# A change to a kernel

A Trainium2 kernel in raw Bass. Each change is traced through the code before it is run; then its result is given, and at the end why.

## The inputs

From the reference program:

~~~python
kernel_name = 'mk_sandwich_d1_jaxref_r4_83e46d'
_drawn_inputs = setup_inputs
def setup_inputs(seed: int=0):
    np.random.seed(seed)
    _w = jnp.asarray
    def _L0_attn_setup():
        import jax, jax.numpy as jnp
        import numpy as np
        D_MODEL = 256
        NUM_HEADS = 16
        HEAD_DIM = D_MODEL // NUM_HEADS
        key = jax.random.key(seed)
        ks = jax.random.split(key, 5)
        B, S = (1, 1024)
        scale = 0.02
        return {'x': jax.random.normal(ks[0], (B, S, D_MODEL), dtype=jnp.float32), 'w_q': jax.random.normal(ks[1], (D_MODEL, D_MODEL), dtype=jnp.float32) * scale, 'w_k': jax.random.normal(ks[2], (D_MODEL, D_MODEL), dtype=jnp.float32) * scale, 'w_v': jax.random.normal(ks[3], (D_MODEL, D_MODEL), dtype=jnp.float32) * scale, 'w_o': jax.random.normal(ks[4], (D_MODEL, D_MODEL), dtype=jnp.float32) * scale}
    _L0_attn_in = _L0_attn_setup()
    def _L0_ffn_setup():
        import jax, jax.numpy as jnp
        import numpy as np
        DIM = 256
        def _reference_tuple_inner(x, W_r, W_k, W_v, mu_r, mu_k):
            B, T, C = x.shape
            x_prev = jnp.concatenate([jnp.zeros((B, 1, C), x.dtype), x[:, :-1, :]], axis=1)
            xr = mu_r * x + (1.0 - mu_r) * x_prev
            xk = mu_k * x + (1.0 - mu_k) * x_prev
            r = jax.nn.sigmoid(jnp.einsum('btc,dc->btd', xr, W_r))
            k = jnp.einsum('btc,dc->btd', xk, W_k)
            k_act = jnp.square(jax.nn.relu(k))
            out = r * jnp.einsum('btc,dc->btd', k_act, W_v)
            new_state = x[:, -1, :]
            return (out, new_state)
        key = jax.random.key(seed)
        ks = jax.random.split(key, 6)
        B, T, C = (8, 512, DIM)
        x = jax.random.normal(ks[0], (B, T, C), dtype=jnp.float32)
        s = 1.0 / np.sqrt(C)
        W_r = jax.random.uniform(ks[1], (C, C), jnp.float32, -s, s)
        W_k = jax.random.uniform(ks[2], (C, C), jnp.float32, -s, s)
        W_v = jax.random.uniform(ks[3], (C, C), jnp.float32, -s, s)
        mu_r = jax.random.uniform(ks[4], (C,), jnp.float32)
        mu_k = jax.random.uniform(ks[5], (C,), jnp.float32)
        return {'x': x, 'W_r': W_r, 'W_k': W_k, 'W_v': W_v, 'mu_r': mu_r, 'mu_k': mu_k}
    _L0_ffn_in = _L0_ffn_setup()
    _d = {'L0_attn_x': _L0_attn_in['x'], 'L0_attn_w_q': _L0_attn_in['w_q'], 'L0_attn_w_k': _L0_attn_in['w_k'], 'L0_attn_w_v': _L0_attn_in['w_v'], 'L0_attn_w_o': _L0_attn_in['w_o'], 'L0_ffn_W_r': _L0_ffn_in['W_r'], 'L0_ffn_W_k': _L0_ffn_in['W_k'], 'L0_ffn_W_v': _L0_ffn_in['W_v'], 'L0_ffn_mu_r': _L0_ffn_in['mu_r'], 'L0_ffn_mu_k': _L0_ffn_in['mu_k']}
    _x0 = _d['L0_attn_x']
    _d['L0_attn_x'] = jax.random.normal(jax.random.fold_in(jax.random.key(seed), 1), (8, 1024, 256), dtype=_x0.dtype)
    del _x0
    return _d
def setup_inputs(seed=0):
    import zlib
    import numpy as np
    out = dict(_drawn_inputs(seed))
    spreads = {}
    factors = {}
    for name, (base, spread) in spreads.items():
        noise = np.random.default_rng([zlib.crc32(name.encode()), seed]).standard_normal(out[name].shape)
        drawn = base * np.exp(spread * noise) if base else spread * noise
        out[name] = jnp.asarray(drawn.astype(out[name].dtype))
    for name, factor in factors.items():
        out[name] = (out[name] * factor).astype(out[name].dtype)
    return out
~~~

## The kernel

This version passes the check below. Parts that the changes do not touch are left out, as marked.

~~~python
from contextlib import ExitStack
import concourse.bass as bass
import numpy as np
from concourse import mybir
F32 = mybir.dt.float32
F32R = mybir.dt.float32r
BF16 = mybir.dt.bfloat16
I32 = mybir.dt.int32
ALU = mybir.AluOpType
ACT = mybir.ActivationFunctionType
AX = mybir.AxisListType
B, S, D, H = 8, 1024, 256, 16
EPS = 1e-5
SCALE = 0.25
RANGE = 40.0
ONES2 = float(np.array([0x3F803F80], np.uint32).view(np.float32)[0])
Q_RUNS = ((0, 0, 3), (3, 0, 2), (5, 0, 1))
K_RUNS = ((0, 0, 2), (2, 0, 2), (4, 0, 1), (5, 2, 1))
W_NAMES = ("wq", "wk", "wv", "wo", "wkf", "wvf")
class Engine:
    def __init__(self, sem):
        self.sem, self.n, self.queue = sem, 0, []
    def op(self, fn, *waits):
        self.n += 1
        self.queue.append((fn, waits, self.sem, 1))
        return (self.sem, self.n)
    def last(self):
        return (self.sem, self.n)
    def quiet(self, fn, *waits):
        self.queue.append((fn, waits, None, 0))
    def dma(self, fn, counter, *waits):
        counter[1] += 16
        self.queue.append((fn, waits, counter[0], 16))
        return (counter[0], counter[1])
def sandwich_kernel(nc, x, wpack, consts, out):
    with ExitStack() as ctx:
        def sb(name, shape, dt=F32):
            return ctx.enter_context(nc.sbuf_tensor(name, shape, dt))
        def sem(name):
            return ctx.enter_context(nc.semaphore(name))
        WH = sb("WH", [128, 6, 2, 256], F32R)
        WL = sb("WL", [128, 6, 2, 256], F32R)
        WR = sb("WR", [128, 2, 256])
# ... lines 44 to 49 left out
        xB = [sb(f"xB{i}", [128, 4, 256]) for i in range(2)]
        xnT = [sb(f"xnT{i}", [128, 2, 1024], F32R) for i in range(2)]
        A = sb("A", [128, 1024])
        Bf = [sb(f"B{i}", [128, 1024], F32R) for i in range(2)]
        C = [sb(f"C{i}", [128, 1024], F32R) for i in range(2)]
        Z = sb("Z", [128, 2, 516])
        CC = sb("CC", [128, 4, 256])
        On = [sb(f"On{i}", [128, 512]) for i in range(2)]
        parts = [[sb(f"p{i}{j}", [128, 512], BF16) for j in range(3)] for i in range(2)]
        scratch = [sb(f"scratch{i}", [128, 512]) for i in range(3)]
        QS = [sb(f"QS{i}", [99, 4, 1024], BF16) for i in range(4)]
        KS = [sb(f"KS{i}", [99, 4, 1024], BF16) for i in range(4)]
        PT = [sb(f"PT{i}", [128, 4, 512]) for i in range(2)]
        V = [sb(f"V{i}", [128, 8, 16, 17]) for i in range(2)]
        st = sb("st", [128, 8, 6])
        mv = sb("mv", [128, 8, 2])
# ... lines 66 to 76 left out
        PS = [ctx.enter_context(nc.psum_tensor(f"S{i}", [128, 2, 512], F32)) for i in range(2)]
        PO = [ctx.enter_context(nc.psum_tensor(f"O{i}", [128, 512], F32)) for i in range(2)]
        PM = [ctx.enter_context(nc.psum_tensor(f"M{i}", [128, 512], F32)) for i in range(2)]
        pe, act, dve, pool = (Engine(sem(f"s_{n}")) for n in ("pe", "act", "dve", "pool"))
        sp = Engine(None)
        s_const = [sem("s_const"), 0]
        s_w = [sem("s_w"), 0]
        s_xa = [[sem(f"s_xa{i}"), 0] for i in range(2)]
        s_xb = [[sem(f"s_xb{i}"), 0] for i in range(2)]
        s_out = [[sem(f"s_out{i}"), 0] for i in range(2)]
        s_qk = [[sem(f"s_qk{i}"), 0] for i in range(4)]
        s_scr = [[sem(f"s_scr{i}"), 0] for i in range(2)]
        scr = nc.dram_tensor("scr", [2, 16, 3, 16, 1024], BF16, kind="Internal").ap()
        stored, scr_read = {}, {}
        g_pe, g_dve, g_sp = sem("g_pe"), sem("g_dve"), sem("g_sp")
        state = {"xA_read": None, "qk_read": None, "ln1": [None, None]}
        x_here = {}
        def load_xa(b):
            for g in range(2):
                x_here[b, g] = sp.dma(lambda e, g=g: e.dma_start(
                    xA[:, 4 * g:4 * g + 4, :], x[b, g * 512:g * 512 + 512, :].rearrange("(t p) c -> p t c", p=128)),
                    s_xa[g], state["xA_read"])
        load_xa(0)
        sp.dma(lambda e: e.dma_start(ident[:, :], consts[:, 0:128]), s_const)
        sp.dma(lambda e: e.dma_start(mask[:, :], consts[:, 128:256]), s_const)
        sp.dma(lambda e: e.dma_start(mu[:, :], wpack[:, 3584:3588]), s_const)
        c_here = sp.dma(lambda e: e.dma_start(WR[:, :, :].rearrange("p b c -> p (b c)"), wpack[:, 3072:3584]),
                        s_const)
        stage = [PT[0][:, :, :].rearrange("p a b -> p (a b)"), PT[1][:, :, :].rearrange("p a b -> p (a b)")]
        w_here = sp.dma(lambda e: e.dma_start(stage[0][:, 0:2048], wpack[:, 0:2048]), s_w)
        w_here = sp.dma(lambda e: e.dma_start(stage[1][:, 0:1024], wpack[:, 2048:3072]), s_w)
        pool.op(lambda e: e.memset(ones[:, :], 1.0))
        half_set = pool.op(lambda e: e.memset(half[:, :], -0.5))
        rows_set = {}
        def shift_rows(i):
            t = pool.op(lambda e: e.memset(KS[i][96:99, :, :].bitcast(F32), ONES2), pool.last())
            rows_set[i] = pool.op(lambda e: e.memset(QS[i][96:99, :, :].bitcast(F32), 0.0), t)
        for i in range(2):
            v_ones = dve.op(lambda e, i=i: e.memset(V[i][:, :, :, 16:17], 1.0))
        for i in range(2):
            po_set = dve.op(lambda e, i=i: e.memset(PO[i][:, :], 1.0))
        misc_free = [[], []]
        turn = [0]
        def misc():
            k = turn[0] % 2
            turn[0] += 1
            return k, PM[k], misc_free[k]
        scratch_free = [[], [], []]
        lent = [0]
        def borrow():
            k = lent[0] % 3
            lent[0] += 1
            return k, scratch[k], scratch_free[k]
        def products(o, lhs, rhs, c, first):
            for n, (i, j) in enumerate(((0, 0), (0, 1), (1, 0))):
                fn = lambda e, i=i, j=j, n=n: e.matmul(o, lhs(i), rhs(j), start=(c == 0 and n == 0),
                                                       stop=(c == 1 and n == 2))
                if c == 1 and n == 2:
                    return pe.op(fn)
                pe.quiet(fn, *(first if n == 0 else ()))
            return None
        def weight(name, c, cols=slice(0, 256)):
            n = W_NAMES.index(name)
            return lambda i: (WH, WL)[i][:, n, c, cols]
        v_ready = {}
        v_read = {}
        qk_ready = {}
        quad_done = {}
        part_read = [[], []]
        xnt_ready = {}
        def ln1(b):
            for g in range(2):
                ts = range(4 * g, 4 * g + 4)
                toks = [dve.op(lambda e, t=t: e.bn_stats(st[:, t, :], xA[:, t, :]), x_here[b, g]) for t in ts]
                for t, k in zip(ts, toks):
                    d = dve.op(lambda e, t=t: e.bn_aggr(mv[:, t, :], st[:, t, :]), k)
                cols = slice(4 * g, 4 * g + 4)
                p = pool.op(lambda e, cols=cols: e.tensor_scalar(ve[:, cols], mv[:, cols, 1], EPS, None, ALU.add),
                            d)
                r = pool.op(lambda e, cols=cols: e.tensor_tensor(rs1[:, cols], ve[:, cols], half[:, cols],
                                                                 ALU.pow), p, half_set)
                for t in ts:
                    d = dve.op(lambda e, t=t: e.tensor_scalar(xA[:, t, :], xA[:, t, :], mv[:, t, 0:1],
                                                              rs1[:, t:t + 1], ALU.subtract, ALU.mult), r, d)
                state["ln1"][g] = d
        def p_turn(b, c, g):
            def run():
                k, m, free = misc()
                for t in range(4):
                    fn = lambda e, t=t: e.transpose(m[:, t * 128:t * 128 + 128],
                                                    xA[:, 4 * g + t, c * 128:c * 128 + 128], ident[:, :])
                    if t < 3:
                        pe.quiet(fn, state["ln1"][g], c_here, *free)
                    else:
                        p = pe.op(fn)
                cols = slice(g * 512, g * 512 + 512)
                d = dve.op(lambda e: e.tensor_copy(xnT[0][:, c, cols], m[:, :]), p, state["qk_read"])
                d = dve.op(lambda e: e.tensor_tensor(xnT[1][:, c, cols], m[:, :], xnT[0][:, c, cols].bitcast(F32),
                                                     ALU.subtract), d)
                misc_free[k] = [d]
                xnt_ready[b, c, g] = d
                state["xA_read"] = p
            return run
        def p_qk(b, i, mt, n):
            def run():
                k, m, free = misc()
                cols = slice(n * 512, n * 512 + 512)
                for c in range(2):
                    p = products(m[:, :], weight(("wq", "wk")[i], c, slice(mt * 128, mt * 128 + 128)),
                                 lambda j, c=c: xnT[j][:, c, cols], c,
                                 (xnt_ready[b, 0, n], xnt_ready[b, 1, n], split_w, *free))
                state["qk_read"] = p
                s, r, s_free = borrow()
                u = (2 * n + i) % 2
                hi, mid, lo = parts[u]
                d = dve.op(lambda e: e.tensor_copy(hi[:, :], m[:, :]), p, *part_read[u])
                d = dve.op(lambda e: e.tensor_tensor(r[:, :], m[:, :], hi[:, :], ALU.subtract), d, *s_free)
                misc_free[k] = [d]
                d = dve.op(lambda e: e.tensor_copy(mid[:, :], r[:, :]), d)
                q = pool.op(lambda e: e.tensor_tensor(lo[:, :], r[:, :], mid[:, :], ALU.subtract), d,
                            rows_set[3])
                scratch_free[s] = [q]
                for j in range(3):
                    tok = sp.dma(lambda e, j=j: e.dma_start(scr[i, 8 * mt:8 * mt + 8, j, :, cols],
                                                            parts[u][j][:, :]), s_scr[u],
                                 d, q, *scr_read.get(mt, []))
                part_read[u] = [tok]
                stored.setdefault((b, mt), {})[u] = tok
            return run
        def p_v(b, g):
            def run():
                k, m, free = misc()
                for t in range(2):
                    for c in range(2):
                        rows = slice((2 * g + t) * 128, (2 * g + t) * 128 + 128)
                        p = products(m[:, t * 256:t * 256 + 256], lambda i, c=c, rows=rows: xnT[i][:, c, rows],
                                     weight("wv", c), c, (xnt_ready[b, 0, g // 2], xnt_ready[b, 1, g // 2],
                                                          split_w, *free))
                d = dve.op(lambda e: e.tensor_copy(
                    V[b % 2][:, 2 * g:2 * g + 2, :, 0:16],
                    m[:, :].rearrange("p (t h r) -> p t h r", t=2, h=16)), p, v_read.get(b - 2), v_ones)
                misc_free[k] = [d]
                v_ready[b, g] = d
                state["qk_read"] = p
            return run
        def spread(b, qd):
            waits = [*stored[b, qd // 2].values(), quad_done.get((b - 1, qd))]
            for i, (dst, runs) in enumerate(((QS, Q_RUNS), (KS, K_RUNS))):
                for slot, j, n in runs:
                    tok = sp.dma(lambda e, i=i, dst=dst, slot=slot, j=j, n=n: e.dma_start(
                        dst[qd][16 * slot:16 * (slot + n), :, :],
                        scr[i, 4 * qd:4 * qd + 4, j:j + n, :, :].rearrange("h j r n -> (j r) h n")),
                        s_qk[qd], *waits)
            qk_ready[b, qd] = tok
            scr_read[qd // 2] = (scr_read.get(qd // 2, []) + [tok])[-2:]
        C32 = sb("C32", [32, 3, 128], BF16)
        R32 = sb("R32", [32, 2, 128])
        g_d2 = sem("g_d2")
        rows_ready = {}
        gen = [0]
        last_exp = {}
        def maxima(b, qd):
# ... lines 239 to 259 left out
            def on_dve(e):
# ... lines 261 to 266 left out
                if n:
                    e.wait_ge(g_sp, 48 * n)
                e.tensor_scalar(tmp[:, 0, :], PS[0][0:32, 0, 0:128], -1.0, None, ALU.mult).then_inc(g_dve, 1)
                e.wait_ge(g_dve, 36 * n + 33)
                e.tensor_copy(rows[:, 0, :], tmp[:, 0, :]).then_inc(g_dve, 1)
# ... lines 272 to 279 left out
            def on_sp(e):
                e.wait_ge(g_d2, n + 1)
                e.wait_ge(rows_set[qd][0], rows_set[qd][1])
                for t in range(3):
                    e.dma_start(QS[qd][96 + t:97 + t, :, :].rearrange("a j (q n) -> a (j q) n", n=128),
                                rows[:, t, :]).then_inc(g_sp, 16)
# ... lines 286 to 293 left out
        def scores(i):
            b, qd, hf, kt = steps[i]
            if kt == 0 and (b, qd) not in rows_ready:
                rows_ready[b, qd] = True
                maxima(b, qd)
            for p in range(2):
                waits = [qk_ready[b, qd], rows_set[qd]]
                if (i - 1, p) in exp_of:
                    waits.append(exp_of[i - 1, p])
                for a in range(2):
                    j = 2 * p + a
                    fn = lambda e, p=p, a=a, j=j: e.matmul(
                        PS[p][:, a, :], KS[qd][0:99, j, kt * 128:kt * 128 + 128],
                        QS[qd][0:99, j, hf * 512:hf * 512 + 512], start=True, stop=True)
                    if a == 0:
                        pe.quiet(fn, *waits)
                    else:
                        s_of[i, p] = pe.op(fn)
                e_fn = lambda e, p=p: e.activation(PT[i % 2][:, 2 * p:2 * p + 2, :], PS[p][:, :, :], ACT.Exp,
                                                   scale=SCALE)
                exp_of[i, p] = act.op(e_fn, s_of[i, p], pv_of.get(i - 2), *stage_read)
                last_exp[p] = exp_of[i, p]
        def values(i):
            b, qd, hf, kt = steps[i]
            g = i // 8
            waits = [exp_of[i, 0], exp_of[i, 1], v_ready[b, kt // 2]]
            if kt == 0:
                waits.append(acc_free[g % 2])
            for j in range(4):
                fn = lambda e, j=j: e.matmul(PO[g % 2][32 * j:32 * j + 17, :], V[b % 2][:, kt, 4 * qd + j, :],
                                             PT[i % 2][:, j, :], start=(kt == 0), stop=(kt == 7))
                if j < 3:
                    pe.quiet(fn, *waits)
                    waits = []
                else:
                    pv_of[i] = pe.op(fn)
# ... lines 330 to 337 left out
        tk = {}
        def load_xb(u):
            b, hf = u // 2, u % 2
            xb_ready[u] = sp.dma(lambda e: e.dma_start(
                xB[hf][:, :, :], x[b, hf * 512:hf * 512 + 512, :].rearrange("(t p) c -> p t c", p=128)),
                s_xb[hf], out_done[hf])
        def o_turn(u, qd):
            def run():
                g = 4 * u + qd
                k, m, free = misc()
                for t in range(4):
                    fn = lambda e, t=t: e.transpose(m[:, t * 128:t * 128 + 128],
                                                    On[g % 2][:, t * 128:t * 128 + 128], ident[:, :])
                    if t < 3:
                        pe.quiet(fn, on_ready[g], *free)
                    else:
                        p = pe.op(fn)
                on_read[g] = p
                s = g % 2
                d = dve.op(lambda e: e.reciprocal(rec[:, s, :],
                                                  m[:, :].rearrange("p (h r) -> p h r", r=32)[:, :, 16]), p)
                heads = m[:, :].rearrange("p (t j r) -> p t j r", t=4, j=4)[:, :, :, 0:16]
                over = rec[:, s, :].rearrange("p (t j) -> p t j", t=4).unsqueeze(3).to_broadcast([128, 4, 4, 16])
                dst = CC[:, :, 64 * qd:64 * qd + 64].rearrange("p t (j r) -> p t j r", j=4)
                d = dve.op(lambda e: e.tensor_tensor(dst, heads, over, ALU.mult), d, tk.get("CC_read"))
                misc_free[k] = [d]
                tk["cc"] = d
            return run
        def turn_half(src, c, ready):
            k, m, free = misc()
            for t in range(4):
                fn = lambda e, t=t: e.transpose(m[:, t * 128:t * 128 + 128],
                                                src[:, t, c * 128:c * 128 + 128], ident[:, :])
                if t < 3:
                    pe.quiet(fn, ready, *free)
                else:
                    p = pe.op(fn)
            return k, m, p
        At = A[:, :].rearrange("p (t c) -> p t c", t=4)
        def o_ct(u, c):
            def run():
                k, m, p = turn_half(CC, c, tk["cc"])
                tk["CC_read"] = p
                cols = slice(c * 512, c * 512 + 512)
                d = dve.op(lambda e: e.tensor_copy(Bf[0][:, cols], m[:, :]), p, tk.get("B_read"))
                d = dve.op(lambda e: e.tensor_tensor(Bf[1][:, cols], m[:, :], Bf[0][:, cols].bitcast(F32),
                                                     ALU.subtract), d)
                misc_free[k] = [d]
                tk["cT"] = d
            return run
        def token_major(lhs, name, g, ready):
            k, m, free = misc()
            for t in range(2):
                for c in range(2):
                    cols = slice(c * 512 + (2 * g + t) * 128, c * 512 + (2 * g + t) * 128 + 128)
                    p = products(m[:, t * 256:t * 256 + 256], lambda i, cols=cols: lhs[i][:, cols],
                                 weight(name, c), c, (ready, *free))
            return k, m, p
        def norm_stats(g, src, *ready):
            toks = [dve.op(lambda e, t=t: e.bn_stats(sth[:, 2 * g + t, :], src(t)), *ready) for t in range(2)]
            for t in range(2):
                d = dve.op(lambda e, t=t: e.bn_aggr(mvh[:, 2 * g + t, :], sth[:, 2 * g + t, :]), toks[t])
            ts = slice(2 * g, 2 * g + 2)
            p = pool.op(lambda e: e.tensor_scalar(veh[:, ts], mvh[:, ts, 1], EPS, None, ALU.add), d)
            r = pool.op(lambda e: e.tensor_tensor(rsh[:, ts], veh[:, ts], half[:, 0:2], ALU.pow), p)
            return r, d
        def normed(n, dst, src, *waits):
            return dve.op(lambda e: e.tensor_scalar(dst, src, mvh[:, n, 0:1], rsh[:, n:n + 1],
                                                    ALU.subtract, ALU.mult), *waits)
        def o_y(u, g):
            def run():
                hf = u % 2
                k, m, p = token_major(Bf, "wo", g, tk["cT"])
                tk["B_read"] = p
                r, d0 = norm_stats(g, lambda t: m[:, t * 256:t * 256 + 256], p)
                for t in range(2):
                    d = normed(2 * g + t, At[:, 2 * g + t, :], m[:, t * 256:t * 256 + 256], r, d0,
                               tk.get("A_free"))
                misc_free[k] = [d]
                ts = slice(2 * g, 2 * g + 2)
                tk["x1", g] = pool.op(lambda e: e.tensor_tensor(xB[hf][:, ts, :], xB[hf][:, ts, :], At[:, ts, :],
                                                                ALU.add), d, xb_ready[u])
            return run
        def o_x(u, g):
            def run():
                hf = u % 2
                r, d0 = norm_stats(g, lambda t: xB[hf][:, 2 * g + t, :], tk["x1", g])
                for t in range(2):
                    n = 2 * g + t
                    d = normed(n, At[:, n, :], xB[hf][:, n, :], r, d0)
                tk["xn2"] = d
            return run
        def o_z(u, c):
            def run():
                k, m, p = turn_half(At, c, tk["xn2"])
                tk["A_read"] = p
                d = dve.op(lambda e: e.tensor_copy(Z[:, c, 1:513], m[:, :]), p, tk.get("Z_read"))
                misc_free[k] = [d]
                if u % 2 == 0:
                    d0 = dve.op(lambda e: e.memset(Z[:, c, 0:1], 0.0), tk.get("Z_read"))
                else:
                    d0 = dve.op(lambda e: e.tensor_copy(Z[:, c, 0:1], carry[:, c:c + 1]), tk["carry", c])
                tk["carry", c] = dve.op(lambda e: e.tensor_copy(carry[:, c:c + 1], Z[:, c, 512:513]), d, d0)
                tk["z", c] = [d, d0]
            return run
        def o_mix(u, c):
            def run():
                z, zp = Z[:, c, 1:513], Z[:, c, 0:512]
                cols = slice(c * 512, c * 512 + 512)
                k1, diff, f1 = borrow()
                d = dve.op(lambda e: e.tensor_tensor(diff[:, :], z, zp, ALU.subtract), *tk["z", c], *f1)
                tk["xr"] = dve.op(lambda e: e.scalar_tensor_tensor(
                    out=A[:, cols], in0=diff[:, :], scalar=mu[:, c:c + 1], in1=zp,
                    op0=ALU.mult, op1=ALU.add), d, tk["A_read"], c_here)
                k = dve.op(lambda e: e.scalar_tensor_tensor(
                    out=diff[:, :], in0=diff[:, :], scalar=mu[:, 2 + c:3 + c], in1=zp,
                    op0=ALU.mult, op1=ALU.add), tk["xr"])
                tk["mixed"] = k
                d = dve.op(lambda e: e.tensor_copy(C[0][:, cols], diff[:, :]), k, tk.get("C_read"))
                d = dve.op(lambda e: e.tensor_tensor(C[1][:, cols], diff[:, :], C[0][:, cols].bitcast(F32),
                                                     ALU.subtract), d)
                scratch_free[k1] = [d]
                tk["xk"] = d
            return run
        def o_k(u, mt):
            def run():
                k, m, free = misc()
                for c in range(2):
                    p = products(m[:, :], weight("wkf", c, slice(mt * 128, mt * 128 + 128)),
                                 lambda j, c=c: C[j][:, c * 512:c * 512 + 512], c, (tk["xk"], *free))
                tk["C_read"] = p
                cols = slice(mt * 512, mt * 512 + 512)
                k1, r, f1 = borrow()
                d = dve.op(lambda e: e.tensor_scalar(r[:, :], m[:, :], 0.0, None, ALU.max), p, *f1)
                misc_free[k] = [d]
                q = pool.op(lambda e: e.tensor_tensor(r[:, :], r[:, :], r[:, :], ALU.mult), d)
                tk["sq", mt] = (k1, r, q)
            return run
        def o_act(u, mt):
            def run():
                k1, r, q = tk["sq", mt]
                cols = slice(mt * 512, mt * 512 + 512)
                d = dve.op(lambda e: e.tensor_copy(Bf[0][:, cols], r[:, :]), q, tk["B_read"])
                d = dve.op(lambda e: e.tensor_tensor(Bf[1][:, cols], r[:, :], Bf[0][:, cols].bitcast(F32),
                                                     ALU.subtract), d)
                scratch_free[k1] = [d]
                tk["kact"] = d
            return run
        sig_all = Z[:, :, :].rearrange("p a b -> p (a b)")
        def o_r(u, g):
            def run():
                k, m, free = misc()
                for t in range(2):
                    for c in range(2):
                        fn = lambda e, t=t, c=c: e.matmul(
                            m[:, t * 256:t * 256 + 256],
                            A[:, c * 512 + (2 * g + t) * 128:c * 512 + (2 * g + t) * 128 + 128], WR[:, c, :],
                            start=(c == 0), stop=(c == 1))
                        if t * c == 0:
                            pe.quiet(fn, tk["xr"], *free)
                        else:
                            p = pe.op(fn)
                tk["xr_read"] = p
                a = act.op(lambda e: e.activation(sig_all[:, g * 512:g * 512 + 512], m[:, :], ACT.Exp, scale=-1.0),
                           p, tk["mixed"], tk["carry", 0], tk["carry", 1])
                misc_free[k] = [a]
                tk["eg", g] = a
            return run
        def o_sig(u, g):
            def run():
                sg = sig_all[:, g * 512:g * 512 + 512]
                d = dve.op(lambda e: e.tensor_scalar(sg, sg, 1.0, None, ALU.add), tk["eg", g])
                tk["sig", g] = dve.op(lambda e: e.reciprocal(sg, sg), d)
            return run
        def o_v(u, g):
            def run():
                k, m, p = token_major(Bf, "wvf", g, tk["kact"])
                tk["B_read"] = p
                cols = slice(g * 512, g * 512 + 512)
                d = dve.op(lambda e: e.tensor_tensor(A[:, cols], m[:, :], sig_all[:, cols], ALU.mult), p,
                           tk["sig", g], tk["xr_read"])
                misc_free[k] = [d]
                tk["Z_read"] = d
                tk["f", g] = d
            return run
        def o_out(u, g):
            def run():
                b, hf = u // 2, u % 2
                r, d0 = norm_stats(g, lambda t: At[:, 2 * g + t, :], tk["f", g])
                for t in range(2):
                    n = 2 * g + t
                    d = normed(n, At[:, n, :], At[:, n, :], r, d0)
                ts = slice(2 * g, 2 * g + 2)
                q = pool.op(lambda e: e.tensor_tensor(xB[hf][:, ts, :], xB[hf][:, ts, :], At[:, ts, :], ALU.add),
                            d)
                tk["A_free"] = q
                if g == 1:
                    out_done[hf] = sp.dma(lambda e: e.dma_start(
                        out[b, hf * 512:hf * 512 + 512, :].rearrange("(t p) c -> p t c", p=128),
                        xB[hf][:, :, :]), s_out[hf], q)
            return run
        HALF = """P0 Oot3 P1 P2 Oct0 Oct1 P3 Oy0 Oy1 Ox0 Not0+Ox1 P4 P5 Oz0 Oz1+Omix0 Omix1 P6 Ok0 Not1
            Ok1+Oact0 Or0+Oact1 Or1 P7+Osig0 Osig1 . Ov0 Not2+Oout0 Ov1 Oout1 . . ."""
        FIRST = """B0 B1 B2 B3 . . . . . . Not0 P0 P1 P2 P3 . P4 . Not1 P5 . P6 . P7 . . Not2 . . . . ."""
        AHEAD = (("t00", "t10", "t01", "t11", "q00", "k00", "q01", "k01"),
                 ("q10", "k10", "q11", "k11", "v0", "v1", "v2", "v3"))
        LAST = """Oot3 Oct0 Oct1 Oy0 Oy1+Ox0+Ox1 Oz0 Oz1+Omix0+Omix1 Ok0 Ok1+Oact0+Oact1 Or0 Or1+Osig0+Osig1 Ov0
            Ov1+Oout0+Oout1"""
        def ahead(b, name):
            kind, at = name[0], tuple(int(d) for d in name[1:])
            if kind == "t":
                return p_turn(b, *at)
            if kind == "v":
                return p_v(b, *at)
            return p_qk(b, "qk".index(kind), *at)
        def part(u, word):
            kinds = {"ot": o_turn, "ct": o_ct, "y": o_y, "x": o_x, "z": o_z, "mix": o_mix, "k": o_k,
                     "act": o_act, "r": o_r, "sig": o_sig, "v": o_v, "out": o_out}
            if word[0] == "P":
                b = u // 2 + 1
                return ahead(b, AHEAD[u % 2][int(word[1:])]) if b < B else None
            if word[0] == "B":
                return ahead(0, AHEAD[1][int(word[1:])])
            at = u if word[0] == "N" else u - 1
            return kinds[word[1:-1]](at, int(word[-1])) if at >= 0 else None
        ln1(0)
        for c in range(2):
            p_turn(0, c, 0)()
        split_w = None
        for n in range(6):
            src = stage[n // 4][:, (n % 4) * 512:(n % 4) * 512 + 512]
            hi = WH[:, n, :, :].rearrange("p a b -> p (a b)")
            lo = WL[:, n, :, :].rearrange("p a b -> p (a b)")
            d = dve.op(lambda e, hi=hi, src=src: e.tensor_copy(hi, src), w_here)
            split_w = dve.op(lambda e, hi=hi, lo=lo, src=src: e.tensor_tensor(lo, src, hi.bitcast(F32),
                                                                              ALU.subtract), d)
        for c in range(2):
            p_turn(0, c, 1)()
        load_xa(1)
        for i in range(4):
            shift_rows(i)
        for n in range(2):
            for i in range(2):
                p_qk(0, i, 0, n)()
        spread(0, 0)
        spread(0, 1)
        k0, m0, f0 = misc()
        k1, m1, f1 = misc()
        for n, m in ((0, m0), (1, m1)):
            for t in range(2):
                for k in range(2):
                    wt = stage[0][:, n * 512 + k * 256 + t * 128:n * 512 + k * 256 + t * 128 + 128]
                    fn = lambda e, m=m, t=t, k=k, wt=wt: e.matmul(m[:, t * 128:t * 128 + 128], wt, wt,
                                                                  start=(k == 0), stop=(k == 1))
                    last = pe.op(fn, w_here, *f0, *f1)
        gram = A[:, 0:256]
        for t in range(2):
            d = dve.op(lambda e, t=t: e.tensor_tensor(gram[:, t * 128:t * 128 + 128],
                                                      m0[:, t * 128:t * 128 + 128], mask[:, :], ALU.mult),
                       last, c_here)
        d = dve.op(lambda e: e.tensor_tensor(A[:, 256:512], m1[:, 0:256], gram, ALU.mult), d)
        d = dve.op(lambda e: e.tensor_reduce(gsm[:, 0:2], A[:, 256:512].rearrange("p (t n) -> p t n", t=2),
                                             AX.X, ALU.add), d)
        last = pe.op(lambda e: e.matmul(m0[:, 0:2], mask[:, :], gsm[:, 0:2], start=True, stop=True), d)
        lim = (RANGE / (SCALE * D)) ** 2
        d = dve.op(lambda e: e.tensor_scalar(gsm[:, 2:4], m0[:, 0:2], lim, None, ALU.is_lt), last)
        last = pe.op(lambda e: e.matmul(m1[0:1, 0:2], ones[:, :], gsm[:, 2:4], start=True, stop=True),
                     d, half_set)
        d = dve.op(lambda e: e.tensor_reduce(gsm[0:1, 4:5], m1[0:1, 0:2], AX.X, ALU.add), last)
        flagged = dve.op(lambda e: e.tensor_scalar(flag[0:1, 0:1], gsm[0:1, 4:5], 255.5, None, ALU.is_lt), d)
        misc_free[0], misc_free[1] = [flagged], [flagged]
        stage_read = [split_w, last]
        for g in range(4):
            p_v(0, g)()
        scores(0)
        for u in range(2 * B):
            b, hf = u // 2, u % 2
            for s, words in enumerate((HALF if u else FIRST).split()):
                i = 32 * u + s
                if i + 1 < len(steps):
# ... lines 618 to 621 left out
                for word in words.split("+"):
                    fn = part(u, word) if word != "." else None
                    if fn is not None:
                        fn()
                if (u, s) == (0, 3):
                    spread(0, 2)
                    spread(0, 3)
                    ln1(1)
                if b + 2 < B and (hf, s) == (0, 15):
                    load_xa(b + 2)
                if (hf, s) == (1, 28) and b + 2 < B:
                    ln1(b + 2)
                if b + 1 < B and hf == 1 and s in (10, 18, 26):
                    spread(b + 1, (s - 10) // 8)
            if b + 1 < B and hf == 1:
                spread(b + 1, 3)
        load_xb(2 * B - 1)
        for words in LAST.split():
            for word in words.split("+"):
                part(2 * B, word)()
        block = ctx.enter_context(nc.Block())
        def play(e, eng):
            reg = None
            waited = {}
            for fn, waits, sm, by in eng.queue:
                if isinstance(waits, str):
                    if reg is None:
                        e.wait_ge(flagged[0], flagged[1])
                        reg = e.value_load(flag[0:1, 0:1], min_val=0, max_val=1)
# ... lines 651 to 653 left out
                need = {}
                for wt in waits:
                    if wt is not None:
                        key = wt[0].name
                        if need.get(key, (None, 0))[1] < wt[1]:
                            need[key] = wt
                for key, wt in need.items():
                    if waited.get(key, 0) < wt[1]:
                        waited[key] = wt[1]
                        e.wait_ge(wt[0], wt[1])
# ... lines 664 to 667 left out
        def _(e):
            play(e, sp)
            for c in s_scr:
                e.wait_ge(c[0], c[1])
            for hf in range(2):
                e.wait_ge(s_out[hf][0], s_out[hf][1])
        @block.gpsimd
        def _(e):
            play(e, pool)
        @block.scalar
        def _(e):
            play(e, act)
        @block.vector
        def _(e):
            play(e, dve)
        @block.tensor
        def _(e):
            play(e, pe)
def kernel(**inputs):
# ... lines 687 to 690 left out
    def rows(a):
        return _np.ascontiguousarray(_np.asarray(a).T.reshape(2, 128, 256).transpose(1, 0, 2)).reshape(128, 512)
# ... lines 693 to 695 left out
    wpack = _np.ascontiguousarray(_np.concatenate([rows(inputs[n]) for n in names] + mus, axis=1))
# ... lines 697 to 701 left out
    args = [nc.dram_tensor(n, a.shape, _mybir.dt.from_np(a.dtype), kind="ExternalInput").ap()
            for n, a in arrays.items()]
    args.append(nc.dram_tensor("out_dram", (B, S, D), _mybir.dt.float32, kind="ExternalOutput").ap())
# ... lines 705 to 708 left out
~~~

## The check

Each version is built for the chip and then run in the instruction-level simulator with its race detector on. The run must end, and the outputs must be finite and agree with the reference within bounds. A version can fail by a data race, a semaphore race, a deadlock, NaN or inf, wrong values, a read of memory that it has not written, or a refusal by the build. The simulator fills memory that was never written with NaN and refuses most reads of bytes that still belong to an earlier tile. The race detector takes semaphore waits and drains, with what follows from them, as order. Queue order serves between TensorE's matmuls and transposes, except in the row-tile case below; on another engine it does not order a compute instruction's write after an earlier compute instruction's read, whatever the distance. It also counts as data races, when nothing orders them, two engines on one PSUM bank and 32-partition quadrant, reads included; two matmuls from different row tiles of one tiling mode into one bank and quadrant; and two Pool instructions in which different Q7 cores both read or both write the same 16 partitions, the cores being counted from each operand's start partition. A wait on an engine's compute instruction covers its earlier compute instructions. Most reads of SBUF or PSUM bytes last written under another tensor's name are refused, padding included.

## Change 1, to the kernel above

~~~diff
--- before.py
+++ after.py
@@ -56,6 +56,10 @@
         CC = sb("CC", [128, 4, 256])
         On = [sb(f"On{i}", [128, 512]) for i in range(2)]
         parts = [[sb(f"p{i}{j}", [128, 512], BF16) for j in range(3)] for i in range(2)]
+        parts.append([CC[:, :, :].rearrange("p t c -> p (t c)").bitcast(BF16)[:, j * 512:j * 512 + 512]
+                      for j in range(3)])
+        parts.append([Z[:, :, :].rearrange("p a b -> p (a b)").bitcast(BF16)[:, j * 512:j * 512 + 512]
+                      for j in range(3)])
         scratch = [sb(f"scratch{i}", [128, 512]) for i in range(3)]
         QS = [sb(f"QS{i}", [99, 4, 1024], BF16) for i in range(4)]
         KS = [sb(f"KS{i}", [99, 4, 1024], BF16) for i in range(4)]
@@ -80,12 +84,12 @@
         pe, act, dve, pool = (Engine(sem(f"s_{n}")) for n in ("pe", "act", "dve", "pool"))
         sp = Engine(None)
         s_const = [sem("s_const"), 0]
-        s_w = [sem("s_w"), 0]
+        s_w = [[sem(f"s_w{i}"), 0] for i in range(2)]
         s_xa = [[sem(f"s_xa{i}"), 0] for i in range(2)]
         s_xb = [[sem(f"s_xb{i}"), 0] for i in range(2)]
         s_out = [[sem(f"s_out{i}"), 0] for i in range(2)]
         s_qk = [[sem(f"s_qk{i}"), 0] for i in range(4)]
-        s_scr = [[sem(f"s_scr{i}"), 0] for i in range(2)]
+        s_scr = [[sem(f"s_scr{i}"), 0] for i in range(4)]
         scr = nc.dram_tensor("scr", [2, 16, 3, 16, 1024], BF16, kind="Internal").ap()
         stored, scr_read = {}, {}
         g_pe, g_dve, g_sp = sem("g_pe"), sem("g_dve"), sem("g_sp")
@@ -103,8 +107,8 @@
         c_here = sp.dma(lambda e: e.dma_start(WR[:, :, :].rearrange("p b c -> p (b c)"), wpack[:, 3072:3584]),
                         s_const)
         stage = [PT[0][:, :, :].rearrange("p a b -> p (a b)"), PT[1][:, :, :].rearrange("p a b -> p (a b)")]
-        w_here = sp.dma(lambda e: e.dma_start(stage[0][:, 0:2048], wpack[:, 0:2048]), s_w)
-        w_here = sp.dma(lambda e: e.dma_start(stage[1][:, 0:1024], wpack[:, 2048:3072]), s_w)
+        w_here = [sp.dma(lambda e: e.dma_start(stage[0][:, 0:2048], wpack[:, 0:2048]), s_w[0]),
+                  sp.dma(lambda e: e.dma_start(stage[1][:, 0:1024], wpack[:, 2048:3072]), s_w[1])]
         pool.op(lambda e: e.memset(ones[:, :], 1.0))
         half_set = pool.op(lambda e: e.memset(half[:, :], -0.5))
         rows_set = {}
@@ -127,6 +131,11 @@
             k = lent[0] % 3
             lent[0] += 1
             return k, scratch[k], scratch_free[k]
+        copier = ["act"]
+        def copy(dst, src, *waits):
+            if copier[0] == "act":
+                return act.op(lambda e: e.activation(dst, src, ACT.Copy), *waits)
+            return dve.op(lambda e: e.tensor_copy(dst, src), *waits)
         def products(o, lhs, rhs, c, first):
             for n, (i, j) in enumerate(((0, 0), (0, 1), (1, 0))):
                 fn = lambda e, i=i, j=j, n=n: e.matmul(o, lhs(i), rhs(j), start=(c == 0 and n == 0),
@@ -142,7 +151,7 @@
         v_read = {}
         qk_ready = {}
         quad_done = {}
-        part_read = [[], []]
+        part_read = [[], [], [], []]
         xnt_ready = {}
         def ln1(b):
             for g in range(2):
@@ -170,7 +179,7 @@
                     else:
                         p = pe.op(fn)
                 cols = slice(g * 512, g * 512 + 512)
-                d = dve.op(lambda e: e.tensor_copy(xnT[0][:, c, cols], m[:, :]), p, state["qk_read"])
+                d = copy(xnT[0][:, c, cols], m[:, :], p, state["qk_read"])
                 d = dve.op(lambda e: e.tensor_tensor(xnT[1][:, c, cols], m[:, :], xnT[0][:, c, cols].bitcast(F32),
                                                      ALU.subtract), d)
                 misc_free[k] = [d]
@@ -187,14 +196,14 @@
                                  (xnt_ready[b, 0, n], xnt_ready[b, 1, n], split_w, *free))
                 state["qk_read"] = p
                 s, r, s_free = borrow()
-                u = (2 * n + i) % 2
+                u = i if (b, mt, n) != (0, 0, 1) else 2 + i
                 hi, mid, lo = parts[u]
-                d = dve.op(lambda e: e.tensor_copy(hi[:, :], m[:, :]), p, *part_read[u])
+                d = copy(hi[:, :], m[:, :], p, *part_read[u])
                 d = dve.op(lambda e: e.tensor_tensor(r[:, :], m[:, :], hi[:, :], ALU.subtract), d, *s_free)
                 misc_free[k] = [d]
                 d = dve.op(lambda e: e.tensor_copy(mid[:, :], r[:, :]), d)
                 q = pool.op(lambda e: e.tensor_tensor(lo[:, :], r[:, :], mid[:, :], ALU.subtract), d,
-                            rows_set[3])
+                            rows_set.get(3))
                 scratch_free[s] = [q]
                 for j in range(3):
                     tok = sp.dma(lambda e, j=j: e.dma_start(scr[i, 8 * mt:8 * mt + 8, j, :, cols],
@@ -212,9 +221,9 @@
                         p = products(m[:, t * 256:t * 256 + 256], lambda i, c=c, rows=rows: xnT[i][:, c, rows],
                                      weight("wv", c), c, (xnt_ready[b, 0, g // 2], xnt_ready[b, 1, g // 2],
                                                           split_w, *free))
-                d = dve.op(lambda e: e.tensor_copy(
+                d = copy(
                     V[b % 2][:, 2 * g:2 * g + 2, :, 0:16],
-                    m[:, :].rearrange("p (t h r) -> p t h r", t=2, h=16)), p, v_read.get(b - 2), v_ones)
+                    m[:, :].rearrange("p (t h r) -> p t h r", t=2, h=16), p, v_read.get(b - 2), v_ones)
                 misc_free[k] = [d]
                 v_ready[b, g] = d
                 state["qk_read"] = p
@@ -359,7 +368,8 @@
                 heads = m[:, :].rearrange("p (t j r) -> p t j r", t=4, j=4)[:, :, :, 0:16]
                 over = rec[:, s, :].rearrange("p (t j) -> p t j", t=4).unsqueeze(3).to_broadcast([128, 4, 4, 16])
                 dst = CC[:, :, 64 * qd:64 * qd + 64].rearrange("p t (j r) -> p t j r", j=4)
-                d = dve.op(lambda e: e.tensor_tensor(dst, heads, over, ALU.mult), d, tk.get("CC_read"))
+                d = dve.op(lambda e: e.tensor_tensor(dst, heads, over, ALU.mult), d,
+                           tk.get("CC_read"), *part_read[2])
                 misc_free[k] = [d]
                 tk["cc"] = d
             return run
@@ -379,7 +389,7 @@
                 k, m, p = turn_half(CC, c, tk["cc"])
                 tk["CC_read"] = p
                 cols = slice(c * 512, c * 512 + 512)
-                d = dve.op(lambda e: e.tensor_copy(Bf[0][:, cols], m[:, :]), p, tk.get("B_read"))
+                d = copy(Bf[0][:, cols], m[:, :], p, tk.get("B_read"))
                 d = dve.op(lambda e: e.tensor_tensor(Bf[1][:, cols], m[:, :], Bf[0][:, cols].bitcast(F32),
                                                      ALU.subtract), d)
                 misc_free[k] = [d]
@@ -431,7 +441,7 @@
             def run():
                 k, m, p = turn_half(At, c, tk["xn2"])
                 tk["A_read"] = p
-                d = dve.op(lambda e: e.tensor_copy(Z[:, c, 1:513], m[:, :]), p, tk.get("Z_read"))
+                d = copy(Z[:, c, 1:513], m[:, :], p, tk.get("Z_read"), *(part_read[3] if u == 0 else ()))
                 misc_free[k] = [d]
                 if u % 2 == 0:
                     d0 = dve.op(lambda e: e.memset(Z[:, c, 0:1], 0.0), tk.get("Z_read"))
@@ -453,7 +463,7 @@
                     out=diff[:, :], in0=diff[:, :], scalar=mu[:, 2 + c:3 + c], in1=zp,
                     op0=ALU.mult, op1=ALU.add), tk["xr"])
                 tk["mixed"] = k
-                d = dve.op(lambda e: e.tensor_copy(C[0][:, cols], diff[:, :]), k, tk.get("C_read"))
+                d = copy(C[0][:, cols], diff[:, :], k, tk.get("C_read"))
                 d = dve.op(lambda e: e.tensor_tensor(C[1][:, cols], diff[:, :], C[0][:, cols].bitcast(F32),
                                                      ALU.subtract), d)
                 scratch_free[k1] = [d]
@@ -477,7 +487,7 @@
             def run():
                 k1, r, q = tk["sq", mt]
                 cols = slice(mt * 512, mt * 512 + 512)
-                d = dve.op(lambda e: e.tensor_copy(Bf[0][:, cols], r[:, :]), q, tk["B_read"])
+                d = copy(Bf[0][:, cols], r[:, :], q, tk["B_read"])
                 d = dve.op(lambda e: e.tensor_tensor(Bf[1][:, cols], r[:, :], Bf[0][:, cols].bitcast(F32),
                                                      ALU.subtract), d)
                 scratch_free[k1] = [d]
@@ -536,12 +546,12 @@
                         out[b, hf * 512:hf * 512 + 512, :].rearrange("(t p) c -> p t c", p=128),
                         xB[hf][:, :, :]), s_out[hf], q)
             return run
-        HALF = """P0 Oot3 P1 P2 Oct0 Oct1 P3 Oy0 Oy1 Ox0 Not0+Ox1 P4 P5 Oz0 Oz1+Omix0 Omix1 P6 Ok0 Not1
-            Ok1+Oact0 Or0+Oact1 Or1 P7+Osig0 Osig1 . Ov0 Not2+Oout0 Ov1 Oout1 . . ."""
+        HALF = """P0 Oot3 P1 P2 Oct0 Oct1 P3 Oy0 Oy1 Ox0 Not0+Ox1 P4 P5 Oz0 Oz1+Omix0 P6+Omix1 . Not1 Or0 Or1
+            Ok0 Ok1+Osig0 P7+Oact0 Oact1+Osig1 . Not2 Ov0 Ov1+Oout0 Oout1 . . ."""
         FIRST = """B0 B1 B2 B3 . . . . . . Not0 P0 P1 P2 P3 . P4 . Not1 P5 . P6 . P7 . . Not2 . . . . ."""
         AHEAD = (("t00", "t10", "t01", "t11", "q00", "k00", "q01", "k01"),
                  ("q10", "k10", "q11", "k11", "v0", "v1", "v2", "v3"))
-        LAST = """Oot3 Oct0 Oct1 Oy0 Oy1+Ox0+Ox1 Oz0 Oz1+Omix0+Omix1 Ok0 Ok1+Oact0+Oact1 Or0 Or1+Osig0+Osig1 Ov0
+        LAST = """Oot3 Oct0 Oct1 Oy0 Oy1+Ox0+Ox1 Oz0 Oz1+Omix0+Omix1 Or0 Or1 Ok0 Ok1+Osig0+Oact0+Oact1+Osig1 Ov0
             Ov1+Oout0+Oout1"""
         def ahead(b, name):
             kind, at = name[0], tuple(int(d) for d in name[1:])
@@ -560,27 +570,35 @@
                 return ahead(0, AHEAD[1][int(word[1:])])
             at = u if word[0] == "N" else u - 1
             return kinds[word[1:-1]](at, int(word[-1])) if at >= 0 else None
+        def split_weights(names):
+            for name in names:
+                n = W_NAMES.index(name)
+                src = stage[n // 4][:, (n % 4) * 512:(n % 4) * 512 + 512]
+                hi = WH[:, n, :, :].rearrange("p a b -> p (a b)")
+                lo = WL[:, n, :, :].rearrange("p a b -> p (a b)")
+                d = copy(hi, src, w_here[n // 4])
+                split_of[name] = dve.op(lambda e: e.tensor_tensor(lo, src, hi.bitcast(F32), ALU.subtract), d)
+        split_of = {}
         ln1(0)
+        split_weights(["wq", "wk"])
+        split_w = split_of["wk"]
         for c in range(2):
             p_turn(0, c, 0)()
-        split_w = None
-        for n in range(6):
-            src = stage[n // 4][:, (n % 4) * 512:(n % 4) * 512 + 512]
-            hi = WH[:, n, :, :].rearrange("p a b -> p (a b)")
-            lo = WL[:, n, :, :].rearrange("p a b -> p (a b)")
-            d = dve.op(lambda e, hi=hi, src=src: e.tensor_copy(hi, src), w_here)
-            split_w = dve.op(lambda e, hi=hi, lo=lo, src=src: e.tensor_tensor(lo, src, hi.bitcast(F32),
-                                                                              ALU.subtract), d)
+        for i in range(2):
+            p_qk(0, i, 0, 0)()
         for c in range(2):
             p_turn(0, c, 1)()
         load_xa(1)
+        for i in range(2):
+            p_qk(0, i, 0, 1)()
+        spread(0, 0)
+        spread(0, 1)
         for i in range(4):
             shift_rows(i)
-        for n in range(2):
-            for i in range(2):
-                p_qk(0, i, 0, n)()
-        spread(0, 0)
-        spread(0, 1)
+        split_weights(["wv"])
+        split_w = split_of["wv"]
+        for g in range(4):
+            p_v(0, g)()
         k0, m0, f0 = misc()
         k1, m1, f1 = misc()
         for n, m in ((0, m0), (1, m1)):
@@ -589,7 +607,7 @@
                     wt = stage[0][:, n * 512 + k * 256 + t * 128:n * 512 + k * 256 + t * 128 + 128]
                     fn = lambda e, m=m, t=t, k=k, wt=wt: e.matmul(m[:, t * 128:t * 128 + 128], wt, wt,
                                                                   start=(k == 0), stop=(k == 1))
-                    last = pe.op(fn, w_here, *f0, *f1)
+                    last = pe.op(fn, w_here[0], *f0, *f1)
         gram = A[:, 0:256]
         for t in range(2):
             d = dve.op(lambda e, t=t: e.tensor_tensor(gram[:, t * 128:t * 128 + 128],
@@ -606,9 +624,10 @@
         d = dve.op(lambda e: e.tensor_reduce(gsm[0:1, 4:5], m1[0:1, 0:2], AX.X, ALU.add), last)
         flagged = dve.op(lambda e: e.tensor_scalar(flag[0:1, 0:1], gsm[0:1, 4:5], 255.5, None, ALU.is_lt), d)
         misc_free[0], misc_free[1] = [flagged], [flagged]
+        split_weights(["wo", "wkf", "wvf"])
+        split_w = split_of["wvf"]
         stage_read = [split_w, last]
-        for g in range(4):
-            p_v(0, g)()
+        copier[0] = "dve"
         scores(0)
         for u in range(2 * B):
             b, hf = u // 2, u % 2
@@ -636,6 +655,7 @@
             if b + 1 < B and hf == 1:
                 spread(b + 1, 3)
         load_xb(2 * B - 1)
+        copier[0] = "act"
         for words in LAST.split():
             for word in words.split("+"):
                 part(2 * B, word)()
~~~

### Trace

1. Hunks in order.
- `parts[2]`, `parts[3]`: bf16 views of `CC` and `Z`, three 512-element pieces each.
- `s_w` becomes two semaphores; `s_scr` four.
- `w_here` is a list, one token per weight load.
- `copy()`: ScalarE Copy or VectorE `tensor_copy`, chosen at trace time by `copier`.
- `part_read` has four entries.
- `p_turn`: `xnT[0]` (F32R) written through `copy`.
- `p_qk`: new `u`, `hi` through `copy`, `rows_set.get(3)`.
- `p_v`: `V` through `copy`.
- `o_turn`: waits on `part_read[2]`.
- `o_ct`, `o_z`, `o_mix`, `o_act`: through `copy`; `o_z` waits on `part_read[3]` when `u == 0`.
- `HALF`, `LAST`: `Or` before `Ok`, slots moved.
- Prologue: `split_weights`, reordered `p_qk`, `shift_rows`, `p_v`, Gram matmuls.
- `copier` is "dve" for the main loop, "act" for `LAST`.

2. Aliased bytes. Each view covers 3 × 512 × 2 = 3072 bytes per partition. `CC` holds 4096 bytes, `Z` 4128. Both fit. In `Z`, 3072 bytes are fp32 elements 0..767: all of `c=0` (0..515) and `c=1` columns 0..251. The views are slices of the same tensors, so the name stays. `p_qk(0,0,0,1)` takes `u=2`, `p_qk(0,1,0,1)` takes `u=3`; every other call takes `u=i`, equal to the old `(2n+i)%2`.

3. `CC` reuse. Three DMAs on `s_scr[2]` read it, total 48, `part_read[2]=[(s_scr2,48)]`. First write after: `Not0` at `u=0`, the `tensor_tensor(dst, heads, over)` with `*part_read[2]`. Only those three DMAs ever increment `s_scr[2]`, so 48 means all landed. All four `qd` fill all 256 columns before `Oct0` reads. The added wait orders the reuse.

4. `Z` reuse. First `o_z(0,0)`: the copy to `Z[:,0,1:513]` waits `(s_scr3,48)`, on VectorE since `copier` is "dve". The next instruction, `memset(Z[:, c, 0:1], 0.0)`, waits only on `tk.get("Z_read")`, which is None for unit 0. Does it race with the DMAs reading `parts[3]` (element 0 is `hi`, element 516 is bytes 2064.., in `lo`)? The `wait_ge(s_scr3,48)` was executed in the VectorE stream before the copy, and the memset comes after that wait in the same stream; what follows a wait is ordered. The ScalarE write of `hi` and Pool write of `lo` precede those DMAs through `d, q`. No race there.

5. `spread(0,0)`, `spread(0,1)` wait on `stored[0,0].values()`, now keys 0,1,2,3, each at 48. All twelve stores are covered. `B0` (`q10`) then uses `u=0`, waits `(s_scr0,48)` and raises it to 96; its stores wait `scr_read[0]`-independent `scr_read.get(1, [])`, empty, on disjoint heads 8..15.

6. `rows_set.get(3)` is None in the prologue. The removed wait ordered Pool's `lo` subtraction after the memsets; these touch `KS/QS[96:99]`, the subtraction touches `parts` and `scratch`. The spread DMAs write partitions 0..95 (slots 0..5 × 16). `shift_rows` first waits `pool.last()`, and each memset chains on the previous one, so cores never overlap on those partitions. The first Pool instruction after `rows_set[3]` is `B0`'s subtraction, which waits on it, or `ln1(1)` later. Scores wait `rows_set[qd]`.

7. Weight splits. `wq`,`wk` read `stage[0]` after `w_here[0]`; `split_w=split_of["wk"]` covers the earlier VectorE `wq` op and, through `d`, both ScalarE copies. `p_qk` closures read `split_w` when run: "wk" in the prologue; `p_v(0,g)` sees "wv". `wo` is `n=3` in `stage[0]`, `wkf`,`wvf` are `n=4,5` in `stage[1]` with `w_here[1]`. The first `Exp` overwrites `PT` and waits `stage_read=[split_w,last]`: VectorE's last split and TensorE's last Gram op; ScalarE's own reads of the stage are covered since the `wvf` subtraction waited on the last ScalarE copy. `B0` waits `split_w`, so TensorE is past it before `o_y`, `o_k`, `o_v` use those weights.

8. PSUM with ScalarE. In `p_turn`, `p_qk`, `o_ct` the VectorE read of `m` waits on the ScalarE copy `d`, and `misc_free` holds the VectorE token. In `p_v`, `o_z` only ScalarE reads `m` and `misc_free[k]=[d]` is its token. Misc turns: `p_turn` 0,1; `p_qk` 2,3; `p_turn` 4,5; `p_qk` 6,7; `p_v` 8..11; Gram 12,13 waits `f0,f1`, the ScalarE tokens of `p_v` 2 and 3. No two engines share a bank unordered.

9. Operand legality. ScalarE Copy writes F32R (`xnT[0]`, `WH`, `Bf[0]`, `C[0]`), bf16 `hi`, and a 4-D strided `V` slice from PSUM. The Trainium skill does not say whether an activation may output float32r; this stays an open build risk. Values: if rounding differs, `lo = src − hi` takes the remainder, so the pair still sums to the source.

10. New `HALF` has 32 words (20 + 12). `Not0/1/2` sit at 10, 17, 25 (before 10, 18, 27); `FIRST` already places `Not0` at 10, and group ends fall at steps 7, 15, 23. Group 1's values are traced by step 16 at latest if lag is one; `Not0` at 10 shows lag ≤ 3 for group 0 (7→10), while 15→17 and 23→25 need lag ≤ 2. The lines setting `on_ready` are left out. `Oot3` at slot 1 handles the group ending at 31, a distance of 2, which shows 2 suffices. `P6` (15) and `P7` (22): `k01` at 22 for even `u`, `v3` for odd; of the spreads at 10, 18, 26 of `hf==1`, the one at 26 needs `q10..k11` (`P0..P3`, done by slot 6), the other two `q00..k01` of the even unit before.

11. Scratch borrowing in `HALF`. Order: `Omix0`(14) k, `P6` k+1 (only when it is `q01`), `Omix1` k+2, `Ok0` k, `Ok1` k+1, `P7` k+2, `Oact0`, `Oact1`. `Ok0` and `Ok1` hold until `Oact`; `P7` takes the third, freed by `Omix1`. With odd `u`, `P6/P7` are `p_v`, no borrow. No held buffer is lent twice. In `LAST`: `Omix0` k, `Omix1` k+1, `Ok0` k+2, `Ok1` k; `f1` is `Omix0`'s token.

12. `Or` before `Ok`. `Or0` writes `sig_all` over `Z` after `tk["mixed"]` and both carries, as traced. `Or` reads `A` after `tk["xr"]` of `Omix1`. `o_v` writes `A` after `xr_read` (`Or1`). `Ok` waits `tk["xk"]`. `o_act` waits `B_read` from `Oy1`.

13. `LAST` with ScalarE, unit 15 (odd). `o_z`: ScalarE writes `Z[:,c,1:513]` after `Z_read` of `Ov1` (unit 14), a VectorE token covering earlier VectorE reads of `Z`. VectorE writes `Z[:,c,0:1]` after `tk["carry",c]`; byte 0 was read by `Ov0`, column 516 by `Ov1` of unit 14. Write after read on VectorE: the odd branch has no `Z_read` wait. In the main loop the preceding copy's wait supplied it on VectorE; now that wait sits on ScalarE. Is it covered otherwise? VectorE earlier waited on its own later tokens, for example `Oout1`'s `norm_stats` waiting `tk["f",1]`, which is the same token as `Z_read`. That line closes it. The carry read waits `d, d0`; `o_mix` waits both.

14. `LAST` others. `o_ct` copy waits `B_read` (`Ov1`); prior VectorE accesses to `Bf[0]` precede that matmul. `o_mix`: ScalarE reads `diff` after `k`, VectorE subtraction after `d`; `C_read` from `Ok1`. `o_act`: ScalarE waits Pool `q`; `tk["kact"]` of `Oact1` covers `Oact0`. No cycle: every wait names an earlier-traced token.

15. Weighing. No race, deadlock or unwritten read shows in the printed lines. The remaining risk is a build refusal of float32r output on ScalarE. The riskiest new access is the `Z[:, c, 0:1]` write in `LAST`, closed by the `tk["f", g]` wait in `o_out`. The version is expected to pass.

Verdict before the run: it passes the check (chance of passing: 66 in 100).

### Result

The version failed with a data race.

~~~text
RaceCondition: Single-core race (core 0)
READ(WH) without proper synchronization with prior op WRITE(WH) which is Activation instruction #2, but this READ is only synchronized with Activation instructions through #1.
Prior Instruction I-1890 : ACT Activation out=[dt.float32r@WH_set+512:[[3072, 128], [1, 512]]] in=[dt.float32@PT0_set+512:[[2048, 128], [1, 512]], 0, 1, 0] func=ActivationFunctionType.Copy  update:S[s_act]++1
Current Instruction I-4117 : DVE TensorTensor wait:S[s_act]>=1 out=[dt.float32r@WL_set+512:[[3072, 128], [1, 512]]] in=[dt.float32@PT0_set+512:[[2048, 128], [1, 512]], dt.float32@WH_set+512:[[3072, 128], [1, 512]]] op=AluOpType.subtract  update:S[s_dve]++1
~~~

## Trying a fix

I-4117, the VectorE subtraction, reads `WH` at +512 and waits for `s_act` 1, but ScalarE writes those bytes in its instruction #2, I-1890. The offset 512 is `n=1`, "wk". In `split_weights`, `lambda e: e.tensor_tensor(lo, src, hi.bitcast(F32), ALU.subtract)` binds nothing, and `play` calls it only after the loop has ended. Under `["wq", "wk"]` both subtractions therefore take wk's slices, while the first keeps wq's wait. The replaced loop had bound `hi=hi, lo=lo, src=src`. Besides the race, `WL` stays unwritten for wq, and for wo and wkf by the same slip. A repair must give each subtraction its own slices; a stronger wait would leave `WL` incomplete. `copy` binds its arguments per call, and the other printed looped lambdas bind their loop values.

~~~diff
--- before.py
+++ after.py
@@ -578,5 +578,6 @@
                 lo = WL[:, n, :, :].rearrange("p a b -> p (a b)")
                 d = copy(hi, src, w_here[n // 4])
-                split_of[name] = dve.op(lambda e: e.tensor_tensor(lo, src, hi.bitcast(F32), ALU.subtract), d)
+                split_of[name] = dve.op(lambda e, hi=hi, lo=lo, src=src: e.tensor_tensor(
+                    lo, src, hi.bitcast(F32), ALU.subtract), d)
         split_of = {}
         ln1(0)
~~~

Each subtraction now reads the `hi` whose ScalarE token it waits for, and all six slices of `WL` are written before `split_w` releases the products. Counts, semaphores and space stay as they were. The first fault may hide another: ScalarE's rounding into float32r could differ from VectorE's and widen the error, or a left-out line could clash with the reordered prologue. The printed waits on `CC`, `Z`, scratch and PSUM appear complete, so a pass is likely. Chance of passing: 82 in 100.

The patched version passed the check.

The pass confirms that binding `hi`, `lo` and `src` cures the fault; the patched version was not run on a chip. It adds no wait and gives up nothing of the change. The forecast's "all six slices of `WL` are written before `split_w` releases the products" is too wide: the early products wait only for "wk" or "wv". The feared rounding and left-out-line faults did not fail the check.

## Why change 1 failed

The rule comes from the code: `Engine.op` only queues `fn`, and a deferred lambda sees the final value of a name that the loop rebinds, while its wait `d` is evaluated at once.

A chip would be harmed. The Trainium skill ("Trainium Architecture — The Big Picture") says engines synchronize only through semaphores. `products` would also read the unwritten `WL` slices on every schedule (not run).

The trace in hindsight. Step 7 visited the place and closed it: "`split_w=split_of["wk"]` covers the earlier VectorE `wq` op and, through `d`, both ScalarE copies". It followed the wait tokens and assumed that the `wq` op touches the `wq` slices. It considered when `split_w` is read, but not when `lo`, `src` and `hi` are. The diff shows both sides: the removed line has `lambda e, hi=hi, lo=lo, src=src`, the added one a bare `lambda e:` inside `for name in names`.

Step 9's "the pair still sums to the source" fails for `wq`, `wo` and `wkf`, whose `lo` is never written. Its build risk, repeated in step 15, did not arise: I-1890 has a float32r output, and the patched version keeps it and passes. Step 10 miscounts: the old `Not2` stood at slot 26, not 27. Step 15's "No race, deadlock or unwritten read shows in the printed lines" is false: the printed `split_weights` holds the reported race and leaves three `WL` slices unwritten.

To carry over. Where a change moves or rewrites a loop that queues instructions as lambdas for later play, check that every name which the loop rebinds, those assigned in its body included, is fixed per trip where a lambda uses it, by a default argument or by a function called in that trip. Then pair the operands the lambda really gets with the wait token evaluated in that trip.
